# A change to a kernel

A Trainium2 kernel in Tile. Each change is traced through the code before it is run; then its result is given, and at the end why.

## The inputs

From the reference program:

~~~python
kernel_name = 'mk_perceiver_d2_seqx_r2_e4c3b0'
~~~

The reference program's inputs, by name, type and shape:

~~~text
x: float32 [1, 512, 512]
ctx_1024: float32 [1, 8192, 512]
mask_BxS2_bk0: bool [1, 8192]
mask_Bx1xSxS2_ik1: int32 [1, 1, 512, 8192]
L0_xattn_Wq: float32 [512, 512]
L0_xattn_bq: float32 [512]
L0_xattn_Wkv: float32 [1024, 512]
L0_xattn_bkv: float32 [1024]
L0_xattn_qn_w: float32 [32]
L0_xattn_qn_b: float32 [32]
L0_xattn_kn_w: float32 [32]
L0_xattn_kn_b: float32 [32]
L0_xattn_Wo: float32 [512, 512]
L0_xattn_bo: float32 [512]
L0_attn_w_qkv: float32 [512, 1536]
L0_attn_b_qkv: float32 [1536]
L0_attn_w_out: float32 [512, 512]
L0_attn_b_out: float32 [512]
L0_ffn_router: float32 [512, 8]
L0_ffn_W1: float32 [8, 512, 2048]
L0_ffn_W2: float32 [8, 2048, 512]
L1_xattn_Wq: float32 [512, 512]
L1_xattn_bq: float32 [512]
L1_xattn_Wk: float32 [512, 512]
L1_xattn_bk: float32 [512]
L1_xattn_Wv: float32 [512, 512]
L1_xattn_bv: float32 [512]
L1_xattn_Wo: float32 [512, 512]
L1_xattn_bo: float32 [512]
L1_attn_cantor_coords: float32 [1024]
L1_attn_Wq: float32 [512, 512]
L1_attn_Wk: float32 [512, 512]
L1_attn_Wv: float32 [512, 512]
L1_attn_Wo: float32 [512, 512]
L1_attn_bo: float32 [512]
L1_ffn_Wg: float32 [512, 8]
L1_ffn_W1: float32 [8, 512, 1024]
L1_ffn_W2: float32 [8, 1024, 512]
~~~

## The kernel

This version passes the check below. Parts that the changes do not touch are left out, as marked.

~~~python
import math
from contextlib import ExitStack
from types import SimpleNamespace
import concourse.bass as bass
import concourse.tile as tile
from concourse import mybir
from concourse._compat import with_exitstack
from concourse.masks import make_identity
F32 = mybir.dt.float32
BF16 = mybir.dt.bfloat16
F8 = mybir.dt.float8e4
I32 = mybir.dt.int32
# ... lines 13 to 16 left out
PSUM = bass.MemoryType.PSUM
P = 128
S = 512
# ... lines 20 to 25 left out
NG = 4
# ... lines 27 to 29 left out
NKT = S2 // P
E = 8
# ... lines 32 to 37 left out
BIG = float(2.0**100)
SCALE = 1.0 / math.sqrt(HD)
HR = 64
SLOTS = 15
PAIRS = (SLOTS + 1) // 2
EARLY = 4
LEAD = 4
# ... lines 45 to 50 left out
):
    nc = tc.nc
    def tile_pool(**kw):
        return tc.tile_pool(reuse_waits="tile", **kw)
    const = ctx.enter_context(tc.tile_pool(name="const", bufs=1))
    small = ctx.enter_context(tc.tile_pool(name="small", bufs=2))
# ... lines 57 to 59 left out
    nc.vector.tensor_scalar(negi, ident, -BIG, None, ALU.mult)
# ... lines 61 to 80 left out
    with tile_pool(name="begins", bufs=1) as tmp, tile_pool(name="beginsps", bufs=1, space=PSUM) as tps:
        t = tmp.tile([1, NCHUNK, CH // P], F32, name="brow")
# ... lines 83 to 103 left out
    steps = const.tile([P, S], F32, name="steps")
    nc.gpsimd.iota(steps, pattern=[[1, S]], base=1, channel_multiplier=0, allow_small_or_imprecise_dtypes=True)
# ... lines 106 to 110 left out
    nc.vector.tensor_scalar(number_of, steps[:, 0:E], 1.0, None, ALU.subtract)
    down = const.tile([P, E], F32, name="down")
    nc.vector.tensor_scalar(down, number_of, -1.0, float(E - 1), ALU.mult, ALU.add)
# ... lines 114 to 120 left out
    for r in range(E):
        nc.gpsimd.memset(ranks[:, r : r + 1], float(RANKS[r]))
    rooms = []
    for i, caps in enumerate((CAPS0, CAPS1)):
        t = const.tile([P, 2, E], F32, name=f"rooms{i}")
        for r in range(E):
            nc.gpsimd.memset(t[:, 0, r : r + 1], float(caps[r]))
            nc.gpsimd.memset(t[:, 1, r : r + 1], float(sum(caps[:r])))
# ... lines 129 to 144 left out
    def rstd_of(pool, ssq, n, count, eps, tag):
        v = pool.tile([P, n], F32, name=f"{tag}_v", tag=f"{tag}_v")
        nc.vector.tensor_scalar(v, ssq, 1.0 / count, eps, ALU.mult, ALU.add)
        nc.scalar.activation(v, v, AF.Sqrt)
        r = pool.tile([P, n], F32, name=f"{tag}_r", tag=f"{tag}_r")
        nc.vector.reciprocal(r, v)
        return r
    def layernorm_t(pool, psum, tag, xnT, off, order=range(NT), after=None):
        xn = pool.tile([P, NT, D], F32, name="xn", tag="xn", bufs=1)
        for t in order:
            st = stats.pop(t, None)
            if st is None:
                st = small.tile([P, 6], F32, name="ln_s", tag="ln_s")
                nc.vector.bn_stats(st, x[:, t, :])
            mv = small.tile([P, 2], F32, name="ln_m", tag="ln_m")
            nc.vector.bn_aggr(mv, st)
            r = small.tile([P, 1], F32, name="ln_r", tag="ln_r")
            nc.vector.tensor_scalar(r, mv[:, 1:2], 1e-5, None, ALU.add)
            nc.scalar.activation(r, r, AF.Sqrt)
            nc.vector.reciprocal(r, r)
            back = small.tile([P, 1], F32, name="ln_b", tag="ln_b")
            nc.vector.tensor_scalar(back, mv[:, 0:1], r, -1.0, ALU.mult, ALU.mult)
# ... lines 167 to 174 left out
            if after is not None:
                after(t, xn)
        return xn
    def x_from(t, ps):
        st = small.tile([P, 6], F32, name=f"ln_s{t}", tag=f"ln_s{t}", bufs=1)
# ... lines 180 to 182 left out
    def head_norm(pool, src, g, w_bc, b_bc, dst, scale=None):
        mean = pool.tile([P, g], F32, name="hn_m", tag="hn_m")
        nc.vector.tensor_reduce(mean, src, AX.X, ALU.add)
        nc.vector.tensor_scalar(mean, mean, 1.0 / HD, None, ALU.mult)
# ... lines 187 to 192 left out
        nc.vector.tensor_tensor(src, src, r.unsqueeze(2).to_broadcast([P, g, HD]), ALU.mult)
        nc.gpsimd.tensor_tensor(src, src, w_bc.unsqueeze(1).to_broadcast([P, g, HD]), ALU.mult)
        b = b_bc.unsqueeze(1).to_broadcast([P, g, HD])
        if scale is None:
            nc.gpsimd.tensor_tensor(dst, src, b, ALU.add)
        else:
            nc.gpsimd.tensor_tensor(src, src, b, ALU.add)
            nc.vector.tensor_scalar(dst, src, scale, None, ALU.mult)
    def project_q(pool, psum, xnT, off, wq, bias, q_nat, norm=None):
        for t in range(NT):
# ... lines 203 to 208 left out
            if bias is None:
# ... lines 210 to 213 left out
            if norm is None:
# ... lines 215 to 253 left out
    def finish_pair(psum, acc, o_nat, p):
# ... lines 255 to 261 left out
        rec = small.tile([P, NT, 2], F32, name="rec", tag="rec")
        nc.vector.reciprocal(rec, tv[:, :, :, HD])
        for j in range(2):
            nc.vector.tensor_tensor(
                o_nat[:, :, (2 * p + j) * HD : (2 * p + j + 1) * HD], tv[:, :, j, 0:HD],
                rec[:, :, j : j + 1].to_broadcast([P, NT, HD]), ALU.mult,
# ... lines 268 to 280 left out
    def attend_group(pool, psum, pacc, qn, kts, keys, values, mask, o_nat):
        def scores(qT, p, kt, w):
            ps = psum.tile([P, 2, S], F32, name="sc", tag="sc")
            m = mask(kt)
            for j in range(2):
                k = keys(kt, p, j)
                r = HR * j
                nc.tensor.matmul(
                    ps[:, j, 0:w], lhsT=k, rhs=qT[r : r + k.shape[0], 0:w],
                    start=True, stop=(m is None),
                )
            if m is not None:
# ... lines 293 to 295 left out
        def maxima(p, hooks):
            qT = q_transposed(pool, psum, qn, p)
            m = pool.tile([P, 2, S], F32, name="mx", tag="mx", bufs=2)
            for i, (kt, w) in enumerate(kts):
                ps = scores(qT, p, kt, w)
                if i == 0:
                    nc.vector.tensor_copy(m, ps)
                else:
                    nc.vector.tensor_tensor(m[:, :, 0:w], m[:, :, 0:w], ps[:, :, 0:w], ALU.max)
                if i in hooks:
                    hooks[i]()
            return m
        def weighted(qT, p, hooks):
            acc = pacc.tile([P, S], F32, name="acc", tag="acc")
            def values_of(i, pT):
                kt, w = kts[i]
                for j in range(2):
                    nc.tensor.matmul(
                        acc[HR * j : HR * j + HD + 1, 0:w], lhsT=values(kt, 2 * p + j),
# ... lines 315 to 317 left out
            for i, (kt, w) in enumerate(kts):
# ... lines 319 to 321 left out
                if last is not None:
# ... lines 323 to 332 left out
        at = min(4, len(kts) - 1)
        m0 = maxima(0, {})
        m1 = maxima(1, {at: lambda: shifted(m0, 0)})
        weighted(qT2[0], 0, {at: lambda: shifted(m1, 1)})
# ... lines 337 to 346 left out
    def value_projection(psum, tag, wv, srcs, bias, dst):
# ... lines 348 to 353 left out
        for i in range(n):
            pv = ps[:, i, :].rearrange("p (h d) -> p h d", d=HD)
            if bias is None:
# ... lines 357 to 366 left out
    def cross_attention0():
        with ExitStack() as st:
# ... lines 369 to 375 left out
            with tile_pool(name="c0q", bufs=2) as qp:
# ... lines 377 to 388 left out
            nc.vector.tensor_scalar(km, km8, 1.0, BIG, ALU.subtract, ALU.mult)
# ... lines 390 to 452 left out
    def cross_attention1():
        with ExitStack() as st:
# ... lines 455 to 461 left out
            with tile_pool(name="c1q", bufs=2) as qp:
# ... lines 463 to 472 left out
            for g in range(NG):
# ... lines 474 to 477 left out
                for i in range(NCHUNK):
                    if g == 0:
                        for k in range(i * TPC, (i + 1) * TPC):
                            mi = mp.tile([P, S], I32, name="mi", tag="mi")
                            nc.gpsimd.dma_start(out=mi, in_=a["mask"][:, k])
                            nc.vector.tensor_scalar(
                                masked[:, k, :], mi, 1.0, None, ALU.is_equal, saturate=False
                            )
                    src = context_tile(ctxp, i)
                    kt = kvp.tile([P, 2, CH], F32, name="kt", tag="kt")
                    key_projection(psum, "mm", wk, lambda c: src[:, c, :], 0, CH, bk[:, 2 * g : 2 * g + 2], kt)
                    vt = kvp.tile([P, TPC, GH, HD + 1], F32, name="vt", tag="vt")
                    value_projection(
                        psum, "mm", wv,
                        [lambda c, k=k: src[:, c, k * P : (k + 1) * P] for k in range(TPC)],
                        bv[:, g * P : (g + 1) * P], vt,
                    )
                    ks.append(kt)
                    vs.append(vt)
                qn = q_rows(pool, q_nat, g, False)
                o_nat = pool.tile([P, NT, P], F32, name="o_nat", tag="o_nat", bufs=1)
                attend_group(
                    pool, psum, pacc, qn, [(k, S) for k in range(NKT)],
                    lambda k, p, j: ks[k // TPC][HR * j : HR * j + HD + 1, p, (k % TPC) * P : (k % TPC + 1) * P],
                    lambda k, h: vs[k // TPC][:, k % TPC, h, :],
                    lambda k: (slice(0, S), masked[:, k, :]), o_nat,
                )
                finish_group(pool, psum, o_nat, wo)
    def tile_list(tmp, psum, counts, bad, tag, out):
        n = NKT
        rows = tmp.tile([n, P], F32, name="crow", tag="crow")
        tp = psum.tile([n, P], F32, name="ctp", tag=tag)
        nc.tensor.transpose(tp, counts, ident)
        yield
        nc.vector.tensor_copy(rows, tp)
        some = tmp.tile([n, 1], F32, name="some", tag="some")
        nc.vector.tensor_reduce(some, rows, AX.X, ALU.max)
        yield
        ps = psum.tile([n, 1], F32, name="plc", tag=tag)
        nc.tensor.matmul(ps, lhsT=tri, rhs=some, start=True, stop=True)
        yield
        place = tmp.tile([n, 1], F32, name="place", tag="place")
        nc.vector.tensor_scalar(place, ps, 1.0, None, ALU.add)
        taken = tmp.tile([n, SLOTS], F32, name="taken", tag="taken")
        nc.vector.tensor_scalar(taken, steps[0:n, 0:SLOTS], place, some, ALU.is_equal, ALU.mult)
        yield
        ps = psum.tile([1, SLOTS + 1], F32, name="row", tag=tag)
        nc.tensor.matmul(ps[:, 0:SLOTS], lhsT=begins, rhs=taken, start=True, stop=True)
        nc.tensor.matmul(ps[:, SLOTS : SLOTS + 1], lhsT=ones[0:n, 0:1], rhs=some, start=True, stop=True)
        keep = psum.tile([P, SLOTS], F32, name="kbp", tag=tag)
        nc.tensor.matmul(keep, lhsT=rows, rhs=taken, start=True, stop=True)
# ... lines 529 to 544 stand in the diff
        step = CH // P
        _, index = nc.values_load_multi_w_load_instructions(
            irow[0:1, 0:SLOTS], engines=(mybir.EngineType.SP,), min_val=0, max_val=NC * step * (NCHUNK - 1) + step - 1,
            skip_runtime_bounds_check_because="where a tile begins, or 0",
        )
        flat = a["ctxT"].rearrange("p n c (h k) -> p (n c h) k", k=P)
        def more():
            i = len(slots)
            if i < PAIRS:
                t = pool.tile([P, NC, 2, P], F32, name="cslot", tag="cslot", bufs=4)
                for h in range(min(2, SLOTS - 2 * i)):
                    nc.sync.dma_start(out=t[:, :, h, :], in_=flat[:, bass.ds(index[2 * i + h], NC, step)])
                slots.append(t)
        return slots, more
    def in_quads(pool, psum, pacc, qT, wo, bv, late, splits=None):
        splits = splits or nc.vector
        count = [0]
        k = SimpleNamespace(ones32=ones[:, 0:HD], most={}, shifts={}, sums={}, o={}, bufs={"s": 3, "m": 3})
        def tile_s(shape=(P, S), name="sc", dtype=F32):
            count[0] += 1
            return psum.tile(list(shape), dtype, name=name, tag="sm"[count[0] % 2], bufs=k.bufs["sm"[count[0] % 2]])
        def subtract(g, h, ps, w=S, start=False, stop=True):
            r = slice(HD * h, HD * h + 3)
            nc.tensor.matmul(ps, lhsT=ones16[r, :], rhs=k.shifts[g][r, 0:w], start=start, stop=stop)
        def shift_of(g):
            neg = pool.tile([P, GH, NT], F32, name="neg", tag="neg")
            def part(i):
                for h in (2 * i, 2 * i + 1):
                    tp = tile_s(name="mtp")
                    for t in range(NT):
                        nc.tensor.transpose(
                            tp[:, t * P : (t + 1) * P], k.most[g][:, h, t * P : (t + 1) * P], ident
                        )
                    nc.vector.tensor_reduce(
                        neg[:, h, :], tp.rearrange("p (t k) -> p t k", k=P), AX.X, ALU.max, negate=True
                    )
            def split():
                rest = neg
                for i in range(3):
                    to = mparts[g % 2][:, :, :, i].rearrange("p t h -> p h t")
                    splits.tensor_copy(to, rest)
                    if i < 2:
                        left = pool.tile([P, GH, NT], F32, name=f"left{i}", tag=f"left{i}")
                        splits.tensor_tensor(left, rest, to, ALU.subtract)
                        rest = left
            def rows():
                tb = tile_s((P, S), "stp", BF16)
                for t in range(NT):
                    nc.tensor.transpose(
                        tb[:, t * P : (t + 1) * P], mparts[g % 2][:, t].rearrange("p h r -> p (h r)"), ident16
                    )
                k.shifts[g] = pool.tile([P, S], BF16, name="shift", tag="shift", bufs=NG)
                nc.vector.tensor_copy(k.shifts[g], tb)
            return [lambda: part(0), lambda: (part(1), split()), rows]
        def begin(g):
            k.sums[g] = [pacc.tile([P, S], F32, name=name, tag=name) for name in ("acc", "den")]
        def divided(g, r, d, den):
            nc.vector.reciprocal(d[:, r], den)
            nc.vector.tensor_tensor(k.o[g][:, r], k.o[g][:, r], d[:, r], ALU.mult)
            if bv is not None:
# ... lines 605 to 610 left out
        def finish(g, pieces=1):
            if pieces > 1:
                for i in range(pieces):
                    r = slice(i * S // pieces, (i + 1) * S // pieces)
# ... lines 615 to 620 left out
            divided(g, slice(0, S), d, d)
        def outputs(g, tiles):
            both = [(t, tile_s(name="ops")) for t in tiles]
            if g == NG - 1:
                for t, ps in both:
                    nc.tensor.matmul(ps, lhsT=ident, rhs=x[:, t, :], start=True, stop=False)
            for t, ps in both:
                nc.tensor.matmul(
                    ps, lhsT=k.o[g][:, t * P : (t + 1) * P], rhs=wo()[:, g, :], start=(g < NG - 1), stop=True
                )
                if g == NG - 1:
                    x_from(t, ps)
                else:
                    nc.vector.tensor_tensor(x[:, t, :], x[:, t, :], ps, ALU.add)
        k.tile_s, k.subtract, k.shift_of = tile_s, subtract, shift_of
        k.begin, k.finish, k.finish_part, k.outputs = begin, finish, finish_part, outputs
        return k
    def in_order(order, steps, k):
        shifts = {}
        for step in order.split():
            name, *n = step[0], *[int(v) for v in step[1:].split(".")]
            if name == "S":
                g, i = n
                if i == 0:
                    shifts[g] = k.shift_of(g)
                shifts[g][i]()
            elif name == "O":
                k.outputs(n[0], range(2 * n[1], 2 * n[1] + 2))
            else:
                steps[name](*n)
    def attend_slots(pool, psum, pacc, kT, vN, qT, kbias, wo, bv, late, keys, settle, values, unit, more, early, aside, beside, extra):
        k = in_quads(pool, psum, pacc, qT, wo, bv, late, nc.gpsimd)
        k.bufs["s"] = 4
        tile_s, subtract, shift_of, most = k.tile_s, k.subtract, k.shift_of, k.most
        n = SLOTS
        def score(g, i, h, ps, stop):
            nc.tensor.matmul(
                ps, lhsT=kT[HD * h : HD * (h + 1), g, i * P : (i + 1) * P], rhs=qT[HD * h : HD * (h + 1), g, :],
                start=True, stop=stop,
            )
        def take(g, i, h, ps):
            if i == 0 and g not in most:
                most[g] = pool.tile([P, GH, S], F32, name="mx", tag="mx", bufs=2)
            to, b = most[g][:, h, :], kbias[:, i : i + 1]
            if i == 0:
                nc.vector.tensor_scalar(to, ps, b, None, ALU.add)
            else:
                nc.vector.scalar_tensor_tensor(to, ps, b, to, ALU.add, ALU.max)
        def maxima(g, i):
            tiles = [tile_s() for _ in range(GH)]
            for h in range(GH):
                score(g, i, h, tiles[h], True)
            for h in range(GH):
# ... lines 674 to 680 stand in the diff
            if made[s // 2] == 4:
                more()
        for s in range(n):
            keep(keys, s)
            if s >= 2:
                settle(s - 2)
            if s >= 3:
                maxima(0, s - 3)
            if (s + 1) * loop // n > s * loop // n:
                keep(values, todo.pop(0))
            unit(s)
# ... lines 692 to 710 stand in the diff
        parts, dens = {g: [] for g in range(NG)}, {}
        behind = []
        def accumulate(lag, halves=(0, 1)):
            if len(behind) < lag:
                return
            g, i, pT = behind[0]
            r = slice(halves[0] * S // 2, (halves[-1] + 1) * S // 2)
            if i == 0 and halves[0] == 0:
                k.sums[g] = pacc.tile([P, S], F32, name="acc", tag="acc")
            for h in range(GH):
                nc.tensor.matmul(
                    k.sums[g][HD * h : HD * (h + 1), r],
                    lhsT=vN[:, i, g * P + HD * h : g * P + HD * (h + 1)],
                    rhs=pT[:, h, r], start=(i == 0 and halves[0] == 0), stop=(i == n - 1 and halves[-1] == 1),
                )
            if halves[-1] == 0:
                return
            behind.pop(0)
            if i == n - 1 and g < NG - 1:
                k.o[g] = late().tile([P, S], F32, name="o", tag="o", bufs=2)
                nc.scalar.copy(k.o[g], k.sums[g])
        def add_up(g, i, pT):
            engine = nc.gpsimd if g < NG - 1 else nc.vector
            if i % 4 == 0 or g == NG - 1 and i >= (n - 1) // 4 * 4:
                parts[g].append(pT)
                return
            to = parts[g][-1]
            if i % 4 == 1:
                to = late().tile([P, GH, S], F32, name="four", tag="four", bufs=5)
            engine.tensor_tensor(to, parts[g][-1], pT, ALU.add)
            parts[g][-1] = to
        def denominators(g, which, end):
            for j in which:
                if j == 0:
                    dens[g] = psum.tile([P, S], F32, name="den", tag="s")
                for h in range(GH):
                    nc.tensor.matmul(
                        dens[g][HD * h : HD * (h + 1), :], lhsT=k.ones32, rhs=parts[g][j][:, h, :],
                        start=(j == 0), stop=(j == end - 1),
                    )
            if g < NG - 1:
                d = late().tile([P, S], F32, name="d", tag="d", bufs=1)
# ... lines 753 to 761 stand in the diff
        def exp(pT, h, i, ps):
            nc.scalar.activation(pT[:, h, :], ps, AF.Exp, bias=kbias[:, i : i + 1])
        for at in range(NG * n):
            g, i = divmod(at, n)
            mg, mi = divmod(at + n + LEAD, n)
            pT = late().tile([P, GH, S], F32, name="pT", tag="pT", bufs=5)
            if mg < NG:
                for j in range(2):
                    w = [psum.tile([P, S], F32, name="sc", tag="s") for _ in range(2)]
                    m = [psum.tile([P, S], F32, name="scm", tag="m", bufs=3) for _ in range(2)]
                    for h in range(2):
                        score(g, i, 2 * j + h, w[h], False)
                    for h in range(2):
                        score(mg, mi, 2 * (1 - j) + h, m[h], True)
                    for h in range(2):
                        subtract(g, 2 * j + h, w[h])
                    for h in range(2):
                        exp(pT, 2 * j + h, i, w[h])
                    for h in range(2):
                        take(mg, mi, 2 * (1 - j) + h, m[h])
                    accumulate(1, (j,))
                if mi == n - 1:
                    for j, f in zip((1, 2, 4), shift_of(mg)):
                        fillers.append((at + j, f))
            else:
                tiles = [tile_s() for _ in range(GH)]
                for h in range(GH):
                    score(g, i, h, tiles[h], False)
                for h in range(GH):
                    subtract(g, h, tiles[h])
                for h in range(GH):
                    exp(pT, h, i, tiles[h])
                accumulate(2)
            add_up(g, i, pT)
# ... lines 796 to 805 stand in the diff
            if fillers and fillers[0][0] <= at:
                fillers.pop(0)[1]()
            if g == NG - 1 and i >= n - 2:
                lone = n - (n - 1) // 4 * 4
                whole = (n - 1) // 4
                end = whole + lone
                denominators(g, range(0, whole - 1) if i == n - 2 else range(whole - 1, end - 2), end)
        accumulate(1)
        denominators(NG - 1, range(end - 2, end), end)
        accumulate(1)
        for _, f in fillers:
            f()
        for i in range(2):
            r = slice(i * S // 2, (i + 1) * S // 2)
            k.finish_part(NG - 1, r, k.sums[NG - 1][:, r], dens[NG - 1][:, r])
        k.outputs(NG - 1, range(NT))
    def columns(pool, vector, tag):
        t = pool.tile([P, NG], F32, name=tag, tag=tag, bufs=1)
        nc.gpsimd.dma_start(out=t, in_=vector.rearrange("(g p) -> p g", p=P))
        return t
    biases = {}
    def columns_of(name):
        bq = columns(const, a[f"{name}_bq"], f"{name}_bq")
        nc.gpsimd.tensor_scalar(bq, bq, SCALE, None, ALU.mult)
        bk = padded_columns(const, a[f"{name}_bkT"], f"{name}_bk")
        biases[name] = bq, bk, columns(const, a[f"{name}_bv"], f"{name}_bv")
    def centre(pool, w):
        w = w.rearrange("p c (h d) -> p c h d", d=HD)
        shape = [P, w.shape[1], w.shape[2]]
        m = pool.tile(shape, F32, name="wm", tag=f"wm{shape[1]}_{shape[2]}")
        nc.vector.tensor_reduce(m, w, AX.X, ALU.add)
        nc.vector.tensor_scalar(m, m, 1.0 / HD, None, ALU.mult)
        nc.vector.tensor_tensor(w, w, m.unsqueeze(3).to_broadcast(shape + [HD]), ALU.subtract)
    def cross_slots0():
        with ExitStack() as st:
            pool = st.enter_context(tile_pool(name="f0", bufs=2))
            psum = st.enter_context(tile_pool(name="f0ps", bufs=4, space=PSUM))
            pacc = st.enter_context(tile_pool(name="f0acc", bufs=1, space=PSUM))
            qT = pool.tile([P, NG, S], F32, name="qTf", tag="qTf", bufs=1)
            kT = pool.tile([P, NG, SLOTS * P], F32, name="kTf", tag="kTf", bufs=1)
            vN = pool.tile([P, SLOTS, D], F32, name="vNf", tag="vNf", bufs=1)
            kv = ExitStack()
            kvp = kv.enter_context(tile_pool(name="f0k", bufs=2))
            qp = kv.enter_context(tile_pool(name="f0q", bufs=2))
            wq = load(qp, a["L0_xattn_WqT"], [P, NC, D], "wq")
# ... lines 851 to 868 left out
            irow, kbias, listed = found
            slots, more = ctx_slots(kvp, irow)
            for _ in range(4):
                more()
            with tc.issue_after(listed.ins):
# ... lines 874 to 878 left out
                nc.vector.tensor_scalar(qs, nw[:, 0:2], SCALE, None, ALU.mult)
# ... lines 880 to 896 left out
            def values(s):
# ... lines 898 to 919 left out
            for v in range(EARLY):
                valued = values(v)
# ... lines 922 to 945 left out
            def scanned():
                for _ in range(32 * (scan.at + 1) // SLOTS - 32 * scan.at // SLOTS):
                    scan.step(kvp)
                scan.at += 1
            def listing():
                if not scan.steps:
                    scan.steps = scan.finish(late(), psum, "s")
                next(scan.steps, None)
# ... lines 954 to 959 left out
            attend_slots(
                pool, psum, pacc, kT, vN, qT, kbias, lambda: over["wo"], bv, late, keys, settle, values, unit,
                more, EARLY, aside, scanned, [listing] * 9,
            )
        return irow
    def unit_rows(pool, src, g):
# ... lines 966 to 970 left out
        nc.vector.tensor_tensor(src, src, r.unsqueeze(2).to_broadcast([P, g, HD]), ALU.mult)
    def cross_slots1(irow, kbias):
        with ExitStack() as st:
# ... lines 974 to 977 left out
            kT = pool.tile([P, NG, SLOTS * P], F32, name="kTf", tag="kTf", bufs=1)
            vN = pool.tile([P, SLOTS, D], F32, name="vNf", tag="vNf", bufs=1)
# ... lines 980 to 984 left out
            slots, more = ctx_slots(kvp, irow)
# ... lines 986 to 1002 left out
            def keys(s):
                m = min(2, SLOTS - s // 2 * 2)
# ... lines 1005 to 1018 left out
            def values(s):
# ... lines 1020 to 1034 left out
            attend_slots(
                pool, psum, pacc, kT, vN, qT, kbias, lambda: over["wo"], bv, late, keys, lambda s: None, values, lambda s: None,
                more, 0, lambda: add_bias(bo), lambda: None, []
            )
    class MaskScan:
        def __init__(self, pieces):
            self.n = NKT // pieces
            self.first = small.tile([P, NKT], F32, name="first", tag="first", bufs=1)
            self.spread = small.tile([P, NKT], F32, name="spread", tag="spread", bufs=1)
            self.i = self.at = 0
            self.steps = None
        def step(self, pool):
# ... lines 1047 to 1049 left out
            mi = pool.tile([P, n, S], I32, name="mi8", tag="mi8", bufs=3)
            tc.keep_in_program_order(nc.sync.dma_start(out=mi, in_=a["mask"][:, i * n : (i + 1) * n]))
            to = slice(i * n, (i + 1) * n)
            tc.keep_in_program_order(nc.gpsimd.tensor_scalar(self.first[:, to], mi[:, :, 0], -1.0, None, ALU.mult))
            for j in range(n):
                c = slice(i * n + j, i * n + j + 1)
                square = pool.tile([P, S], F32, name="square", tag="square", bufs=1)
                tc.keep_in_program_order(
# ... lines 1058 to 1062 left out
        def finish(self, tmp, psum, tag):
            assert self.i * self.n == NKT
            counts = tmp.tile([P, NKT], F32, name="cnt1", tag="cnt")
            nc.vector.tensor_scalar(counts, self.first, -1.0, None, ALU.not_equal)
            odd = tmp.tile([P, 1], F32, name="odd", tag="odd")
# ... lines 1068 to 1072 left out
            bad = tmp.tile([1, 1], F32, name="bad", tag="bad")
            nc.vector.tensor_reduce(bad, bp, AX.X, ALU.max)
            yield
            self.list = []
            yield from tile_list(tmp, psum, counts, bad, tag, self.list)
# ... lines 1078 to 1095 left out
    def project(k, w, xnT, off, to, bias, scale):
# ... lines 1097 to 1099 left out
        if bias is None:
# ... lines 1101 to 1103 left out
    def self_attention0(pool):
        with ExitStack() as st:
            psum = st.enter_context(tile_pool(name="s0ps", bufs=3, space=PSUM))
            pacc = st.enter_context(tile_pool(name="s0acc", bufs=1, space=PSUM))
            before = pool.tile([P, P], BF16, name="before", tag="before", bufs=1)
# ... lines 1109 to 1139 left out
            def scores(g, i, shifted):
# ... lines 1141 to 1143 left out
                for h in range(GH):
                    r = slice(HD * h, HD * (h + 1))
# ... lines 1146 to 1155 left out
            def maxima(g, i):
                tiles, w = scores(g, i, False)
                if i == 0:
                    k.most[g] = pool.tile([P, GH, S], F32, name="mx", tag="mx", bufs=2)
                for h in range(GH):
                    to = k.most[g][:, h, 0:w]
                    if i == 0:
                        nc.vector.tensor_copy(to, tiles[h])
                    else:
                        nc.vector.tensor_tensor(to, to, tiles[h][:, 0:w], ALU.max)
            def sums():
                if not last:
                    return
                g, i, w, pT = last.pop()
# ... lines 1170 to 1197 left out
            def end(t):
                r = slice(t * P, (t + 1) * P)
# ... lines 1200 to 1209 left out
            def tail(t):
                k.outputs(NG - 1, (t,))
            in_order(
# ... lines 1213 to 1216 left out
                {"q": query, "k": key, "M": maxima, "W": weighted, "F": finish, "E": end, "T": tail}, k,
            )
    def self_attention1(pool):
        W = S + 2 * PAD
        with ExitStack() as st:
# ... lines 1222 to 1259 left out
            def maxima(g):
                tiles = [k.tile_s() for _ in range(GH)]
                for w in range(NW):
                    for h in range(GH):
                        r = slice(HD * h, HD * (h + 1))
                        nc.tensor.matmul(
                            tiles[h][:, w * BAND : (w + 1) * BAND],
                            lhsT=kT[r, g, w * BAND : w * BAND + P], rhs=qT[r, g, w * BAND : (w + 1) * BAND],
                            start=(w == 0), stop=(w == NW - 1),
                        )
                k.most[g] = pool.tile([P, GH, S], F32, name="sw", tag="mx", bufs=3)
                for h in range(GH):
                    nc.vector.tensor_tensor(k.most[g][:, h, :], tiles[h], band, ALU.add)
# ... lines 1273 to 1296 left out
            in_order(
                "q0 k0 M0 q1 S0.0 k1 S0.1 M1 q2 S0.2 S1.0 W0 k2 S1.1 M2 F0 S1.2 q3 S2.0 W1 k3 S2.1 "
                "O0.0 M3 F1 S2.2 O0.1 S3.0 W2 S3.1 O1.0 F2 O1.1 S3.2 W3 O2.0 F3 O2.1 O3.0 O3.1",
                {"q": query, "k": key, "M": maxima, "W": weighted, "F": finish}, k,
            )
    def gates_of(pool, ps, softmax_first):
# ... lines 1303 to 1314 left out
        if softmax_first:
            nc.vector.tensor_reduce(sm, ex, AX.X, ALU.add)
            nc.vector.reciprocal(sm, sm)
            nc.vector.tensor_tensor(ex, ex, wide(sm), ALU.mult)
        by = ex if softmax_first else lg
# ... lines 1320 to 1323 left out
        nc.vector.tensor_tensor(c1, other, one, ALU.is_equal)
        nc.vector.tensor_tensor(c1, c1, earlier.unsqueeze(1).to_broadcast(four), ALU.mult)
        nc.vector.tensor_tensor(c2, other, one, ALU.is_gt)
# ... lines 1327 to 1329 left out
        nc.vector.tensor_tensor(ex, ex, sel, ALU.mult)
# ... lines 1331 to 1333 left out
        nc.vector.reciprocal(sm, sm)
        nc.vector.tensor_tensor(gates, ex, wide(sm), ALU.mult)
        return gates, sel
    def by_rank(keep, pool, psum, sel, gates, room):
# ... lines 1338 to 1355 left out
        nc.vector.scalar_tensor_tensor(key, count, float(E), down, ALU.mult, ALU.add)
# ... lines 1357 to 1359 left out
        nc.vector.tensor_tensor(
            cmp, key.unsqueeze(1).to_broadcast(sq), key.unsqueeze(2).to_broadcast(sq), ALU.is_gt
# ... lines 1362 to 1364 left out
        nc.vector.tensor_tensor(
            has, erank.unsqueeze(1).to_broadcast(sq), ranks.unsqueeze(2).to_broadcast(sq), ALU.is_equal
        )
        row = pool.tile([P, 2 * E + 1], F32, name="erow", tag="erow", bufs=1)
        for to, of in ((0, number), (E + 1, count)):
            nc.vector.tensor_tensor(cmp, has, of.unsqueeze(1).to_broadcast(sq), ALU.mult)
            nc.vector.tensor_reduce(row[:, to : to + E], cmp, AX.X, ALU.add)
        more = pool.tile([P, E], F32, name="more", tag="more", bufs=1)
        nc.vector.tensor_tensor(more, row[:, E + 1 : 2 * E + 1], room, ALU.is_gt)
        nc.vector.tensor_reduce(row[:, E : E + 1], more, AX.X, ALU.max)
        irow = keep.tile([P, 2 * E + 1], I32, name="eirow", tag="eirow", bufs=1)
        nc.vector.tensor_copy(irow, row)
        place = pool.tile([P, NT, E], F32, name="place", tag="placee", bufs=1)
        nc.vector.scalar_tensor_tensor(place, ps[:, 0:NT, :], 1.0, sel, ALU.add, ALU.mult)
        out = []
        four = [P, NT, E, E]
        for src, name in ((place, "pr"), (gates, "gr")):
            c = pool.tile(four, F32, name=f"c_{name}", tag="c1", bufs=1)
            nc.vector.tensor_tensor(
                c, has.unsqueeze(1).to_broadcast(four), src.unsqueeze(2).to_broadcast(four), ALU.mult
            )
            o = keep.tile([P, NT, E], F32, name=name, tag=name, bufs=1)
            nc.vector.tensor_reduce(o, c, AX.X, ALU.add)
            out.append(o)
        return irow, *out
    def packed_places(keep, pool, psum, place, gate, caps, room, by_dma):
# ... lines 1391 to 1395 left out
        ok, row = t8("ok"), t8("prow")
        nc.vector.tensor_tensor(ok, place, room[:, 0, :].unsqueeze(1).to_broadcast(wide), ALU.is_le)
        nc.vector.scalar_tensor_tensor(ok, place, 0.0, ok, ALU.is_gt, ALU.mult)
        nc.vector.tensor_tensor(row, place, room[:, 1, :].unsqueeze(1).to_broadcast(wide), ALU.add)
        nc.vector.tensor_tensor(row, row, ok, ALU.mult)
# ... lines 1401 to 1406 left out
        rows = two(row, "prow2").rearrange("p j t -> p (j t)")
# ... lines 1408 to 1415 left out
        nc.vector.scalar_tensor_tensor(inside, block, -float(P), rows, ALU.mult, ALU.add)
        nc.vector.tensor_scalar(inside, inside, float(P), None, ALU.add)
# ... lines 1418 to 1421 left out
        nc.vector.tensor_tensor(
            number, number, own_row.unsqueeze(1).unsqueeze(3).to_broadcast([P, 2, NT, nblk]), ALU.mult
        )
        ps = psum.tile([P, nblk], F32, name="lists", tag="m")
        for k in range(2 * NT):
            at = pool.tile([P, P], F32, name="at1", tag="at1", bufs=2)
            nc.vector.tensor_scalar(at, steps[:, 0:P], inside[:, k : k + 1], None, ALU.is_equal)
            nc.tensor.matmul(ps, lhsT=at, rhs=past[:, k, :], start=(k == 0), stop=(k == 2 * NT - 1))
        token_of = keep.tile([P, nblk], I32, name="token_of", tag="token_of", bufs=1)
        nc.vector.tensor_copy(token_of, ps)
        def answers_of():
            some = two(row[:, :, 0:by_dma], "arow2")
            of = keep.tile([P, 2 * NT], I32, name="rows_of", tag="rows_of", bufs=1)
            nc.vector.tensor_copy(of, some.rearrange("p j t -> p (j t)"))
            g = t8("gin")
            nc.vector.tensor_tensor(g, gate, ok, ALU.mult)
            gates = keep.tile([P, 2, NT], F32, name="gates2", tag="gates2", bufs=1)
# ... lines 1439 to 1441 left out
            nc.vector.tensor_tensor(
                first, row[:, :, 0:by_dma], some[:, 0, :].unsqueeze(2).to_broadcast(narrow), ALU.is_equal
            )
            nc.vector.tensor_tensor(first, first, g[:, :, 0:by_dma], ALU.mult)
# ... lines 1446 to 1449 left out
    def ffn(wp, pool, w1, w2, ff, layer, act, softmax_first, caps, order):
# ... lines 1451 to 1454 left out
        W = 256
# ... lines 1456 to 1468 left out
        with ExitStack() as st:
            psum = st.enter_context(tile_pool(name="fps", bufs=2, space=PSUM))
            pacc = st.enter_context(tile_pool(name="facc", bufs=1, space=PSUM))
            inner = st.enter_context(tile_pool(name="finner", bufs=2))
# ... lines 1473 to 1483 left out
            irow, place, gate = by_rank(pool, inner, psum, sel, gates, room[:, 0, :])
            _, experts = nc.values_load_multi_w_load_instructions(
                irow[0:1, 0:E], engines=(mybir.EngineType.SP,), min_val=0, max_val=E - 1,
# ... lines 1487 to 1503 left out
            def one_hot(to, r, gated):
                for t in range(NT):
                    nc.vector.tensor_scalar(
                        to[:, t, :], steps[:, 0 : caps[r]], place[:, t, r : r + 1],
                        gate[:, t, r : r + 1] if gated else None, ALU.is_equal,
                        *([ALU.mult] if gated else []),
                    )
            def gather():
                k = caps[0]
                at = inner.tile([P, NT, W], F32, name="at", tag="at", bufs=1)
                one_hot(at[:, :, 0:k], 0, False)
                for i in range(2):
                    ps = psum.tile([P, 2, W], F32, name="gps", tag="m")
                    for j in range(2):
                        c = 2 * i + j
                        for t in range(NT):
                            nc.tensor.matmul(
                                ps[:, j, 0:k], lhsT=xn[:, t, c * P : (c + 1) * P], rhs=at[:, t, 0:k],
# ... lines 1522 to 1594 left out
            def fetch():
                if blocks:
                    b = blocks.pop(0)
# ... lines 1598 to 1601 left out
            for i in range(E * n):
# ... lines 1603 to 1605 left out
                if last is not None:
# ... lines 1607 to 1614 left out
                if i % n == n - 2 and r + 1 < E:
                    while waiting and waiting[0][0] * P < starts[r + 1] + caps[r + 1]:
                        waiting.pop(0)[1]()
# ... lines 1618 to 1636 left out
            for got, g, t in late:
                nc.vector.scalar_tensor_tensor(x[:, t, :], got, g, x[:, t, :], ALU.mult, ALU.add)
# ... lines 1639 to 1649 left out
        flag = nc.values_load(
            irow[0:1, E : E + 1], min_val=0, max_val=1, skip_runtime_bounds_check_because="0 or 1"
        )
        with tc.If(flag > 0):
            rest(wp, pool, weights, irow, place, gate, xn, n, act, caps)
            for t, st in stats.items():
                nc.vector.bn_stats(st, x[:, t, :])
    def rest(wp, pool, weights, irow, place, gate, xn, n, act, caps):
        with ExitStack() as st:
            psum = st.enter_context(tile_pool(name="rps", bufs=2, space=PSUM))
            pacc = st.enter_context(tile_pool(name="racc", bufs=1, space=PSUM))
            big = st.enter_context(tile_pool(name="rest", bufs=1))
            for r in range(E):
                k = min(S, 2 * S // (RANKS[r] + 1)) - caps[r]
                count = nc.values_load(
                    irow[0:1, E + 1 + r : E + 2 + r], min_val=0, max_val=S,
                    skip_runtime_bounds_check_because="a count of tokens",
                )
                with tc.If(count > caps[r]):
                    _, (expert,) = nc.values_load_multi_w_load_instructions(
                        irow[0:1, r : r + 1], engines=(mybir.EngineType.SP,), min_val=0, max_val=E - 1,
# ... lines 1671 to 1673 left out
                    nc.vector.tensor_scalar(off, place[:, :, r], float(caps[r]), None, ALU.subtract)
                    at = big.tile([P, NT, S], F32, name="at2", tag="at2")
                    for t in range(NT):
                        nc.vector.tensor_scalar(at[:, t, 0:k], steps[:, 0:k], off[:, t : t + 1], None, ALU.is_equal)
                    xg = big.tile([P, NC, S], F32, name="xg2", tag="xg2")
                    for c in range(NC):
                        ps = psum.tile([P, S], F32, name="gps2", tag="m")
                        for t in range(NT):
                            nc.tensor.matmul(
                                ps[:, 0:k], lhsT=xn[:, t, c * P : (c + 1) * P], rhs=at[:, t, 0:k],
# ... lines 1684 to 1686 left out
                    for t in range(NT):
                        nc.vector.tensor_scalar(at[:, t, 0:k], at[:, t, 0:k], gate[:, t, r : r + 1], None, ALU.mult)
# ... lines 1689 to 1709 left out
                    for b in range(0, k, P):
                        m = min(P, k - b)
                        rows = []
                        for src, name in ((yT, "yb2"), (at, "gb2")):
# ... lines 1714 to 1720 left out
                            ps = psum.tile([P, D], F32, name="xps2", tag="m")
                            nc.tensor.matmul(
                                ps, lhsT=rows[1][0:m, t * P : (t + 1) * P], rhs=rows[0][0:m, :],
                                start=True, stop=True,
                            )
                            nc.vector.tensor_tensor(x[:, t, :], x[:, t, :], ps, ALU.add)
    def sized(pool, dst):
        sg = pool.tile([P, 512], F32, name="sg", tag="sg", bufs=2)
        if len(dst.shape) == 2:
            return sg[:, 0 : dst.shape[1]]
        return sg.rearrange("p (i k) -> p i k", i=dst.shape[1])[:, :, 0 : dst.shape[2]]
    def silu(pool, dst, ps):
        sg = sized(pool, dst)
        nc.scalar.activation(sg, ps, AF.Sigmoid)
        nc.vector.tensor_tensor(dst, sg, ps, ALU.mult)
    def relu_squared(pool, dst, ps):
        r = sized(pool, dst)
        nc.scalar.activation(r, ps, AF.Relu)
        nc.vector.tensor_tensor(dst, r, r, ALU.mult)
    def self_and_ffn(name, attend, *of_ffn):
        with ExitStack() as st:
            with tile_pool(name=f"{name}a", bufs=2) as pool:
                attend(pool)
            wp = st.enter_context(tile_pool(name=f"{name}w", bufs=4))
            with tile_pool(name=f"{name}f", bufs=2) as pool:
                ffn(wp, pool, *of_ffn)
    scans = {}
    def rest_of_layer0():
        self_and_ffn(
            "l0", self_attention0, a["L0_ffn_W1"], a["L0_ffn_W2"], 2048, 0, silu, False,
            CAPS0, tuple(reversed(range(NT))),
        )
    def rest_of_layer1():
        self_and_ffn(
            "l1", self_attention1, a["L1_ffn_W1"], a["L1_ffn_W2"], 1024, 1,
            relu_squared, True, CAPS1, range(NT),
        )
    def load_x():
        for t in range(NT):
            nc.sync.dma_start(out=x[:, t, :], in_=a["x"][0, t * P : (t + 1) * P, :])
    def store_x():
        nc.sync.dma_start(out=out.rearrange("b (t p) d -> p (b t) d", p=P), in_=x)
    c8 = const.tile([P, NKT], U8, name="c8")
    nc.sync.dma_start(out=c8, in_=a["key_mask"])
    load_x()
# ... lines 1766 to 1774 stand in the diff
        worst, min_val=0, max_val=2 * NKT,
        skip_runtime_bounds_check_because="a count of at most NKT, or that and NKT",
    )
    with tc.If(n > SLOTS):
        load_x()
        with tile_pool(name="osb", bufs=1) as op:
            for i in range(2):
                o = op.tile([P, S], F32, name=f"osb{i}", tag=f"osb{i}")
                nc.gpsimd.memset(o, 0.0)
                osb.append(o)
            cross_attention0()
        rest_of_layer0()
        osb.clear()
        with tile_pool(name="osb1", bufs=1) as op:
            for i in range(2):
                o = op.tile([P, S], F32, name=f"osb1{i}", tag=f"osb1{i}")
                nc.gpsimd.memset(o, 0.0)
                osb.append(o)
            cross_attention1()
        rest_of_layer1()
        store_x()
def _rows(w):
    return w.reshape(NC, P, -1).transpose(1, 0, 2)
def _groups(w):
    return w.reshape(NC, P, NG, P).transpose(1, 2, 0, 3)
def _padded_groups(w):
    import numpy as np
    z = np.zeros((D, H, HR), w.dtype)
    z[:, :, :HD] = w.reshape(D, H, HD)
    return z.reshape(NC, P, NG, GH * HR).transpose(1, 2, 0, 3)
def _padded_bias(b):
    import numpy as np
    z = np.zeros((H, HR), np.float32)
    if b is not None:
        z[:, :HD] = b.reshape(H, HD)
    z[:, HD] = 1.0
    return z.reshape(H // 2, P).T
def _band():
    import numpy as np
    off = np.arange(-BAND // 2, BAND // 2)
    count = np.zeros((S, S))
    for i in range(S):
        np.add.at(count[i], np.clip(i + off, 0, S - 1), 1.0)
    band = np.full((P, S), -BIG)
# ... lines 1819 to 1878 left out
~~~

## The check

Each version is built for the chip and then run in the instruction-level simulator with its race detector on. The run must end, and the outputs must be finite and agree with the reference within bounds. A version can fail by a data race, a semaphore race, a deadlock, NaN or inf, wrong values, a read of memory that it has not written, or a refusal by the build. The simulator fills memory that was never written with NaN and refuses most reads of bytes that still belong to an earlier tile. Tile gives a tile its slot at its first write; tiles of one tag take their slots in the order in which the code first writes them, while other ready work may be reordered; a deadlock over slots is found when the kernel is built. The race detector takes semaphore waits and drains, with what follows from them, as order. Queue order serves between TensorE's matmuls and transposes, except in the row-tile case below; on another engine it does not order a compute instruction's write after an earlier compute instruction's read, whatever the distance. It also counts as data races, when nothing orders them, two engines on one PSUM bank and 32-partition quadrant, reads included; two matmuls from different row tiles of one tiling mode into one bank and quadrant; and two Pool instructions in which different Q7 cores both read or both write the same 16 partitions, the cores being counted from each operand's start partition. A wait on an engine's compute instruction covers its earlier compute instructions. Most reads of SBUF or PSUM bytes last written under another tensor's name are refused, padding included.

## Change 1, to the kernel above

~~~diff
--- before.py
+++ after.py
@@ -529,16 +529,17 @@
         yield
         row = tmp.tile([1, SLOTS + 1], F32, name="row", tag="row")
         nc.vector.tensor_copy(row, ps)
-        none = tmp.tile([1, 1], F32, name="none", tag="none")
-        nc.vector.tensor_scalar(none, row[:, SLOTS : SLOTS + 1], 0.0, None, ALU.is_equal)
-        if bad is not None:
-            nc.vector.tensor_tensor(none, none, bad, ALU.add)
-        nc.vector.tensor_scalar(none, none, 0.0, float(n), ALU.is_gt, ALU.mult)
-        nc.vector.tensor_tensor(row[:, SLOTS : SLOTS + 1], row[:, SLOTS : SLOTS + 1], none, ALU.add)
-        irow = small.tile([1, SLOTS + 1], I32, name="irow", tag="irow")
-        end = nc.vector.tensor_copy(irow, row)
         kbias = small.tile([P, SLOTS], F32, name="kbias", tag="kbias")
         nc.vector.tensor_scalar(kbias, keep, 1.0, BIG, ALU.subtract, ALU.mult)
+        engine = nc.vector if bad is None else nc.gpsimd
+        none = tmp.tile([1, 1], F32, name="none", tag="none")
+        engine.tensor_scalar(none, row[:, SLOTS : SLOTS + 1], 0.0, None, ALU.is_equal)
+        if bad is not None:
+            engine.tensor_tensor(none, none, bad, ALU.add)
+        engine.tensor_scalar(none, none, 0.0, float(n), ALU.is_gt, ALU.mult)
+        engine.tensor_tensor(row[:, SLOTS : SLOTS + 1], row[:, SLOTS : SLOTS + 1], none, ALU.add)
+        irow = small.tile([1, SLOTS + 1], I32, name="irow", tag="irow")
+        end = engine.tensor_copy(irow, row)
         out.extend((irow, kbias, end))
     def ctx_slots(pool, irow):
         slots = []
@@ -674,7 +675,7 @@
                 take(g, i, h, tiles[h])
         made = [min(2, max(0, early - 2 * c)) for c in range(PAIRS)]
         todo = list(range(early, n))
-        loop = len(todo) - 3
+        loop = len(todo) - 5
         def keep(make, s):
             make(s)
             made[s // 2] += 1
@@ -692,19 +693,21 @@
             if s == 3:
                 aside()
             beside()
+            if (n - 1 - s) % 2 == 0 and s > n - 1 - 2 * LEAD:
+                maxima(1, (s - (n + 1 - 2 * LEAD)) // 2)
         settle(n - 2)
-        steps = shift_of(0)
         maxima(0, n - 3)
         keep(values, todo.pop(0))
         settle(n - 1)
         maxima(0, n - 2)
         keep(values, todo.pop(0))
+        steps = shift_of(0)
         maxima(0, n - 1)
+        keep(values, todo.pop(0))
         steps[0]()
         keep(values, todo.pop(0))
         steps[1]()
-        for i in range(LEAD):
-            maxima(1, i)
+        keep(values, todo.pop(0))
         steps[2]()
         assert not todo
         fillers = list(enumerate(extra, 2))
@@ -753,9 +756,9 @@
                 nc.scalar.copy(d, dens[g])
                 dens[g] = d
         def divide(g, i):
-            r = slice(i * S // 2, (i + 1) * S // 2)
-            nc.vector.reciprocal(dens[g][:, r], dens[g][:, r])
-            if i == 0:
+            r = slice(i * S // 4, (i + 1) * S // 4)
+            tc.keep_in_program_order(nc.vector.reciprocal(dens[g][:, r], dens[g][:, r]))
+            if i < 3:
                 return
             nc.gpsimd.tensor_tensor(k.o[g], k.o[g], dens[g], ALU.mult)
             nc.gpsimd.tensor_scalar(k.o[g], k.o[g], bv[:, g : g + 1], None, ALU.add)
@@ -796,10 +799,9 @@
             if i == n - 1 and g < NG - 1:
                 fillers.extend((
                     (at + 3, lambda g=g: denominators(g, range(len(parts[g])), len(parts[g]))),
-                    (at + 4, lambda g=g: divide(g, 0)),
-                    (at + 5, lambda g=g: divide(g, 1)),
-                    (at + 7, lambda g=g: k.outputs(g, (0, 1))),
-                    (at + 8, lambda g=g: k.outputs(g, (2, 3))),
+                    *((at + 4 + j, lambda g=g, j=j: divide(g, j)) for j in range(4)),
+                    (at + 10, lambda g=g: k.outputs(g, (0, 1))),
+                    (at + 11, lambda g=g: k.outputs(g, (2, 3))),
                 ))
             behind.append((g, i, pT))
             fillers.sort(key=lambda f: f[0])
@@ -1766,9 +1768,9 @@
     irow0 = cross_slots0()
     rest_of_layer0()
     irow1, kbias1, _ = scans[0].list
+    cross_slots1(irow1, kbias1)
     worst = const.tile([1, 1], I32, name="worst")
-    nc.vector.tensor_tensor(worst, irow0[:, SLOTS : SLOTS + 1], irow1[:, SLOTS : SLOTS + 1], ALU.max)
-    cross_slots1(irow1, kbias1)
+    tc.keep_in_program_order(nc.vector.tensor_tensor(worst, irow0[:, SLOTS : SLOTS + 1], irow1[:, SLOTS : SLOTS + 1], ALU.max))
     rest_of_layer1()
     store_x()
     n = nc.values_load(
~~~

### Trace

**Step 1. The hunks.**
- `tile_list`: `kbias` is written before `none`. The `none`, `row` and `irow` work goes to Pool when `bad` is given. It touches `row`, `none`, `bad`, `irow` and PSUM tile `keep`.
- `loop = len(todo) - 5` instead of 3.
- Slot loop: `maxima(1, ...)` runs inside it. It touches `kT`, `qT`, `most[1]` and PSUM tags "s" and "m".
- Tail: `shift_of(0)` comes later, there are two more `keep(values, ...)`, and the LEAD loop is gone.
- `divide`: quarters instead of halves, with reciprocals kept in program order.
- Fillers: four divides at +4..+7, outputs at +10 and +11.
- `worst`: computed after `cross_slots1`, kept in order.

**Step 2. Operands of `tile_list`.** With `bad` set the engine is `nc.gpsimd`. Does any moved operand lie in PSUM? `row` is `tmp.tile`, filled by `nc.vector.tensor_copy(row, ps)`, and `none` is also from `tmp`. `bad` is `tmp.tile([1, 1])`, written by a Vector reduce. `irow` comes from `small`. All four are SBUF. The PSUM read of `keep` stays on `nc.vector`. The float-to-int copy handles counts of at most 2*32, so fp32 is exact. Every access starts at partition 0 on one partition, so one Q7 core serves them all, and different cores never meet on these bytes. The Trainium skill lists `tensor_copy` among Pool's common operations. It does not say that comparison ops are barred from it.

**Step 3. Who relies on `end`?** `with tc.issue_after(listed.ins)` hangs on the list used by `cross_slots0`. The construction of that list is left out. The mask scan's entry is dropped: `irow1, kbias1, _ = scans[0].list`. A call with `bad` None keeps Vector as before. Only `kbias` swaps places with the chain, and it reads nothing from `row`.

**Step 4. Count of values.** In layer 0 `todo` = 4..14, length 11, so `loop` = 6. The test `(s+1)*6//15 > s*6//15` holds at s = 2, 4, 7, 9, 12, 14, giving values 4..9. The tail has five keeps: 10, 11, 12, 13, 14. In layer 1 the length is 15 and `loop` = 10. Pops fall at s = 1, 2, 4, 5, 7, 8, 10, 11, 13, 14, giving 0..9, and five remain. `assert not todo` holds both times.

**Step 5. Is each context pair loaded before keys need it?** Slower values delay `more()`.
Layer 0: four pairs are preloaded and `made` starts 2, 2, 0, ... Pair 0 reaches 4 at s=1 (pair 4 is fetched), pair 1 at s=3 (pair 5). Pair 2 has values 4 at s=2, keys 4 and values 5 at s=4, keys 5 at s=5 (pair 6). Pair 3 has values 7 at s=9 (pair 7). Keys 8 need pair 4 at s=8, keys 12 need pair 6, keys 14 need pair 7: all present.
Layer 1: the initial `more()` calls are in left-out lines; with four of them, pairs complete at s = 2, 5, 8, 11, fetching 4, 5, 6, 7. Needs are at s = 8, 10, 12, 14. Pair 6 arrives in program order at s=8 and pair 7 at s=11, both early enough. Each fetch takes the buffer of a pair whose keys and values are already issued, so `bufs=4` forms no cycle. Pair 4 completes at s=14, and `if i < PAIRS` makes that `more()` empty.

**Step 6. The early maxima.** `(14 - s) % 2 == 0 and s > 6` gives s = 8, 10, 12, 14. The index is `(s - 8)//2` = 0, 1, 2, 3, exactly the four removed calls. The main loop then starts at `divmod(0 + 19, 15)` = (1, 4), so nothing is skipped or doubled. At s=8 `settle(6)` has run, and slot 0 was settled at s=2. At s=14 slot 3 was settled at s=5. `kbias` is complete.
Does `qT[..., 1, :]` exist by s=8? Its writers, and what `unit` does in layer 0, are left out. In layer 1 `unit` is `lambda s: None`, so no query work hides there. Group 0 is already read at s=3. The question stays open for layer 0's unseen lines.

**Step 7. `mx` and PSUM slots.** `most[0]` is first written at s=3 and `most[1]` at s=8, with `bufs=2`. `most[2]` first appears at mg=2, mi=0, at=11. By then the group 0 transposes of `steps[0]` and `steps[1]` have been issued, so its slot can be freed. Each `maxima` takes two "s" and two "m" tiles, within 4 and 3, and leaves the parity of `count` alone. With one "acc" bank the total is 8 banks. Calls to `maxima(0, ...)` already stand between the same hidden calls.

**Step 8. Tail order.** `steps = shift_of(0)` only requests `neg`, whose slot comes with the first write in `part(0)`. `steps[0]` follows `maxima(0, n - 1)`, so all 15 slots are in `most[0]`. Part 0, part 1 with split, and rows keep their order. The interleaved values write `vN`, which the first accumulate reads only at at=1, after every keep.

**Step 9. Fillers.** Layer 0 extras sit at 2..10. Shift steps for g=1 are added at at=10, at 11, 12 and 14. At at=14 come 17, 18, 19, 20, 21, 24, 25. For g=2 the shifts are 26, 27, 29, so outputs at 24 and 25 delay none of them even with one pop per trip. Rows at 29 precede the first subtract of g=2 at 30. The next round is 32..36, 39, 40, then 41, 42, 44. The last is 47..51, 54, 55, before 59.

**Step 10. `o` and `d`.** `k.o[0]` is written in trip 15, before divide at 18. `k.o[2]` comes from the item of at=44, popped in trip 46 because lag 2 starts at 41; denominators run at 47. The slot of `o[0]` is free after outputs at 25. `d` has one buffer: written at 17, final read at 21, next written at 32.

**Step 11. Quarters.** `i * S // 4` gives 0, 128, 256, 384, each 128 wide, so all 512 columns are inverted once. `if i < 3: return` leaves the Pool multiply to j=3, after all four. `j=j` binds the index. Order agrees with the data dependences, so keeping it adds no backward edge.

**Step 12. `worst`.** `irow0` and `irow1` come from `small`, tag "irow", two slots. No printed call inside `cross_slots1` makes a third. `worst` still precedes `nc.values_load`, and Pool's write of `irow1` is a tracked tile dependence.

**Step 13. Weighing.** No certain fault was found. The riskiest new access is `maxima(1, 0)` at s=8 reading `qT` group 1 in layer 0, whose writer is not printed. Its key side is closed by `settle(s - 2)`. The new Pool chain is second, closed by `row = tmp.tile(...)` being SBUF. The forecast is a pass, with small remaining risk of an unwritten read or a build refusal.

Verdict before the run: it passes the check (chance of passing: 87 in 100).

### Result

The version passed the check. It also gave the right result on a Trainium2 chip.

## Why change 1 passed

A near version was refused by the build:

~~~text
AssertionError: tensor_tensor on nc.gpsimd: max on dt.int32 tiles is rejected by neuron-cc (NCC_EBIR039 "Integer operation max with dtype int32 not supported on Pool engine"): the neuron-cc build used here keeps 32-bit integer compares, max and min on the Vector engine by policy (the compiler back end's canOpExecuteOnPool), not for want of a Pool datapath; use nc.vector.tensor_tensor, and revisit this check if neuron-cc changes that policy
  line 1878, in kernel: tile_perceiver(tc, args, out)
  line 1772, in tile_perceiver: nc.gpsimd.tensor_tensor(worst, irow0[:, SLOTS : SLOTS + 1], irow1[:, SLOTS : SLOTS + 1], ALU.max)
~~~

From that version to this one:

~~~diff
--- before.py
+++ after.py
@@ -1769,7 +1769,7 @@
     rest_of_layer0()
     irow1, kbias1, _ = scans[0].list
+    cross_slots1(irow1, kbias1)
     worst = const.tile([1, 1], I32, name="worst")
-    nc.gpsimd.tensor_tensor(worst, irow0[:, SLOTS : SLOTS + 1], irow1[:, SLOTS : SLOTS + 1], ALU.max)
-    cross_slots1(irow1, kbias1)
+    tc.keep_in_program_order(nc.vector.tensor_tensor(worst, irow0[:, SLOTS : SLOTS + 1], irow1[:, SLOTS : SLOTS + 1], ALU.max))
     rest_of_layer1()
     store_x()
~~~

The rule comes from the message: the build refuses `tensor_tensor` with `max` on int32 tiles on Pool, because that compiler keeps 32-bit integer compares, max and min on Vector by policy. The near version wrote `nc.gpsimd.tensor_tensor(worst, ..., ALU.max)`. There `worst` is `const.tile([1, 1], I32, ...)`, and both inputs are int32 `irow` columns. Its message quotes exactly that line. This version issues the same operation through `nc.vector.tensor_tensor`, wrapped in `tc.keep_in_program_order` and placed after `cross_slots1(irow1, kbias1)`. The engine name is what answers the refusal. Whether the old place with Vector would also pass with the other hunks of this change, or the new place without the wrapper, is not run here.

The same change moves other compares to Pool, `ALU.is_equal` and `ALU.is_gt` in `tile_list`. They stay outside the message's rule because `none`, as declared by `tmp.tile([1, 1], F32, ...)`, and `row` are fp32. The int32 tile `irow` is touched there only by `engine.tensor_copy(irow, row)`, which is not a compare, max or min. The PSUM tile `keep` is still read by `nc.vector.tensor_scalar(kbias, keep, ...)`, as it must be, since the PSUM page bars Pool from PSUM.

The trace in hindsight. The forecast was right. Step 2 carried most of it by placing the Pool operands in SBUF, and steps 4 to 11 recount correctly: five tail values, maxima at s = 8, 10, 12, 14, divides at 18 to 21.

Step 2 has one false phrase: "counts of at most 2*32". The copy into `irow` also converts the tile starts, bounded by `NC * step * (NCHUNK - 1) + step - 1`.

Step 12 checked slots and order of `worst` but missed the dtype rule for its engine, where the near version broke. Step 2 likewise did not separate fp32 compares from int32 ones.

Steps 3, 5 and 6 leaned on left-out lines. The pass settles for this version the doubts on Pool compares and on layer 0's `qT` group 1 at s = 8.

To carry over. When a compare, max or min moves between Vector and Pool, check the instruction and the dtype of its tiles as well as their memory: this build refuses an int32 `max` in `tensor_tensor` on Pool, while the fp32 `tensor_scalar` compares moved in the same change were accepted.
